# A change to a kernel

A Trainium2 kernel in raw Bass. Each change is traced through the code before it is run; then its result is given, and at the end why.

## The inputs

The reference program's inputs, by name, type and shape:

~~~text
x: float32 [8, 128, 512]
itok_B_0_23: int32 [8]
condB_coeffs: float32 [8]
L0_cond_W: float32 [512, 512]
L0_cond_b: float32 [512]
L0_cond_lora_As: float32 [32, 512, 16]
L0_cond_lora_Bs: float32 [32, 16, 512]
L0_attn_Wq: float32 [512, 4096]
L0_attn_Wk: float32 [512, 1024]
L0_attn_Wv: float32 [512, 1024]
L0_attn_Wo: float32 [4096, 512]
L0_attn_bo: float32 [512]
L0_ffn_gate_w: float32 [513, 3]
L0_ffn_gate_b: float32 [3]
L0_ffn_w1: float32 [3, 512, 512]
L0_ffn_b1: float32 [3, 512]
L0_ffn_w2: float32 [3, 512, 512]
L0_ffn_b2: float32 [3, 512]
~~~

## The kernel

This version passes the check below. Parts that the changes do not touch are left out, as marked.

~~~python
from contextlib import ExitStack
import concourse.bass as bass
from concourse import mybir
ALU = mybir.AluOpType
ACT = mybir.ActivationFunctionType
F32 = mybir.dt.float32
F32R = mybir.dt.float32r
I32 = mybir.dt.int32
AX_X = mybir.AxisListType.X
P = 128
B = 8
C = 512
KT = C // P
NG = 8
REP = 4
R = 16
LORA_SCALE = 2.0
NE = 3
VISION = int(P * 0.3)
ITEMS = NG * B
WA = C + 2 * P
HEADS = REP + 1
MASKED = -1e30
LOOP_FROM, LOOP_TO, UNROLL = 4, 56, 4
STEPS = ITEMS + 4
PREP_AT = ITEMS - 4
UNITS = [(0, 0), (1, 0), (0, 1), (1, 1), (2, 0), (2, 1)]
def live(m):
    return not isinstance(m, int) or 0 <= m < ITEMS
def reached(eng, sem, value):
    if not isinstance(value, int) or value > 0:
        eng.wait_ge(sem, value)
def tiles_in(n):
    j = 2 * (n - ITEMS - 1) if isinstance(n, int) else -1
    return (j, j + 1) if j >= 0 else ()
def steps(eng, step):
    for n in range(LOOP_FROM):
        step(n, n % UNROLL)
    with eng.Fori(LOOP_FROM // UNROLL, LOOP_TO // UNROLL, 1) as i:
        for u in range(UNROLL):
            step(i * UNROLL + u, u)
    for n in range(LOOP_TO, STEPS):
        step(n, n % UNROLL)
def adaln_attention_moe(nc, x, itok, coeffs, W, bias, lora_As, lora_Bs, Wq, Wk, Wv, Wo, bo,
                        gate_w, gate_b, w1, b1, w2, b2,
                        c_cos, c_sin, c_mask, c_ident, c_lora, c_mean, c_first, out):
    with ExitStack() as ctx:
        place = [16512]
        def sb(name, cols, dt=F32, at=None):
            start = place[0] if at is None else at
            if at is None:
                place[0] += (cols * 4 + 31) // 32 * 32
            return nc.alloc_sbuf_tensor_at(name, [P, cols], dt, offset=start)
        acc = sb("acc", B * C)
# ... lines 55 to 79 left out
        at_qkT = place[0]
        qkT = sb("qkT", HEADS * P)
        at_v = place[0]
        v_hi, v_lo = sb("v_hi", 4 * P, F32R), sb("v_lo", 4 * P, F32R)
        at_probs = place[0]
        probs = sb("probs", C)
        pT_hi, pT_lo = sb("pT_hi", C, F32R), sb("pT_lo", C, F32R)
        oT_hi, oT_lo = sb("oT_hi", C, F32R), sb("oT_lo", C, F32R)
        cos_t, sin_t = sb("cos_t", HEADS * P), sb("sin_t", HEADS * P)
        mask = sb("mask", P)
        neg_max, row_sum, row_inv = sb("neg_max", 8), sb("row_sum", 8), sb("row_inv", 8)
        at_cond = place[0]
        xT_hi, xT_lo = sb("xT_hi", KT * B * P, F32R), sb("xT_lo", KT * B * P, F32R)
        bo_bc = sb("bo_bc", C)
        W_sb = sb("W_sb", KT * C, at=at_wa + 4 * 4 * WA)
        u_hi = sb("u_hi", B * P, F32R, at=at_wa + 4 * 14 * WA)
        u_lo = sb("u_lo", B * P, F32R, at=at_wa + 4 * 4 * WA + 4 * KT * C)
        WT_hi = sb("WT_hi", KT * C, F32R, at=at_wo + 4 * 4 * C)
        WT_lo = sb("WT_lo", KT * C, F32R, at=at_wo + 4 * 12 * C)
        la_raw = sb("la_raw", B * KT * R, at=at_qkT)
        la_hi, la_lo = (sb(f"la_{i}", B * KT * R, F32R, at=at_v + 4 * i * C) for i in range(2))
        lb_raw = sb("lb_raw", C, at=at_probs)
        u_f = sb("u_f", B * P, at=at_probs + 4 * C)
        lb_hi, lb_lo = (sb(f"lb_{i}", C, F32R, at=at_probs + 4 * (3 + i) * C) for i in range(2))
        h2T_hi = sb("h2T_hi", KT * B * P, F32R, at=at_cond)
        h2T_lo = sb("h2T_lo", KT * B * P, F32R, at=at_cond + 4 * KT * B * P)
        square, even, low = ([sb(f"{name}{q}", C, at=at_hT + 4 * C * (2 * i + q)) for q in range(2)]
                             for i, name in enumerate(("square", "even", "low")))
        h2 = [sb(f"h2_{q}", C, at=at_cond + 8 * KT * B * P + 4 * C * q) for q in range(2)]
        h2_of = lambda r: h2[r % 2]
        late = [at_hT + 4 * C * 6]
        def sb_late(name, cols, dt=F32):
            late[0] += cols * 4
            assert late[0] <= at_cond
            return sb(name, cols, dt, at=late[0] - cols * 4)
# ... lines 115 to 118 left out
        psum = ctx.enter_context(nc.psum_tensor("psum", [P, 8 * 512], F32))
        def bank(i, lo=0, hi=512):
            return psum[:, i * 512 + lo:i * 512 + hi]
        Q_BANK, KV_BANK, T_BANK, H2_BANK, S_BANK, PT_BANK, PV_BANK, Y_BANK = range(8)
        DOWN_BANKS = (S_BANK, PT_BANK, T_BANK, H2_BANK)
        KT_AT = 2 * P
        def sem(name):
            return ctx.enter_context(nc.semaphore(name))
        s_x, s_W, s_lora = [sem(f"s_x{i}") for i in range(4)], sem("s_W"), sem("s_lora")
        s_ident, s_small, s_const = sem("s_ident"), sem("s_small"), sem("s_const")
        s_issue, s_b2, s_bias, s_lora_hl = sem("s_issue"), sem("s_b2"), sem("s_bias"), sem("s_lora_hl")
        s_raw_a = [sem("s_raw_a0"), sem("s_raw_a1")]
        s_raw_o = [sem("s_raw_o0"), sem("s_raw_o1")]
        s_wa_hi, s_wa_lo, s_wo_hi, s_wo_lo = sem("s_wa_hi"), sem("s_wa_lo"), sem("s_wo_hi"), sem("s_wo_lo")
        s_tr, s_tr_hi, s_tr_lo = sem("s_tr"), sem("s_tr_hi"), sem("s_tr_lo")
        s_u, s_uT, s_cond, s_hT, s_acc0 = sem("s_u"), sem("s_uT"), sem("s_cond"), sem("s_hT"), sem("s_acc0")
        s_prep0, s_gate = sem("s_prep0"), sem("s_gate")
        s_hs_hi, s_hs_lo, s_qkv, s_v_hi, s_v_lo = (sem("s_hs_hi"), sem("s_hs_lo"), sem("s_qkv"),
                                                   sem("s_v_hi"), sem("s_v_lo"))
        s_rot, s_qk, s_T, s_qkT, s_S = sem("s_rot"), sem("s_qk"), sem("s_T"), sem("s_qkT"), sem("s_S")
        s_masked, s_max, s_exp, s_inv, s_probs = (sem("s_masked"), sem("s_max"), sem("s_exp"),
                                                   sem("s_inv"), sem("s_probs"))
        s_PT, s_pT_hi, s_pT_lo = sem("s_PT"), sem("s_pT_hi"), sem("s_pT_lo")
        s_PV, s_oT_hi, s_oT_lo = sem("s_PV"), sem("s_oT_hi"), sem("s_oT_lo")
        s_Y, s_acc = sem("s_Y"), sem("s_acc")
        s_square, s_quad, s_even, s_poly, s_abs = (sem("s_square"), sem("s_quad"), sem("s_even"),
                                                   sem("s_poly"), sem("s_abs"))
        s_h2T, s_h2_hi, s_h2_lo, s_logit = sem("s_h2T"), sem("s_h2_hi"), sem("s_h2_lo"), sem("s_logit")
        s_gmax, s_gexp, s_rank, s_pick, s_link = (sem("s_gmax"), sem("s_gexp"), sem("s_rank"),
                                                  sem("s_pick"), sem("s_link"))
        s_up, s_act, s_a_hi, s_a_lo, s_down, s_moe = (sem("s_up"), sem("s_act"), sem("s_a_hi"),
                                                      sem("s_a_lo"), sem("s_down"), sem("s_moe"))
        s_gate_mm, s_gate_T = sem("s_gate_mm"), sem("s_gate_T")
        s_out = sem("s_out")
        s_link_pool = sem("s_link_pool")
        N_SMALL, N_CONST = 3, 9
        EXPERT0 = 4 * NG
        def load_a(eng, c, slot):
            reached(eng, s_wa_lo, c - 1)
            eng.sem_inc(s_issue, 1)
            to = raw_a[:, slot * WA:(slot + 1) * WA]
            if isinstance(c, int) and c >= EXPERT0:
                e, k = divmod(c - EXPERT0, KT)
                eng.dma_start(to[:, 0:C], w1[e, k * P:(k + 1) * P, :]).then_inc(s_raw_a[slot], 48)
                return
            rows, g = bass.ds((c & 3) * P, P), (c >> 2) & 7
            eng.dma_start(to[:, 0:C], Wq[rows, bass.ds(g * C, C)]).then_inc(s_raw_a[slot], 16)
            eng.dma_start(to[:, C:C + P], Wk[rows, bass.ds(g * P, P)]).then_inc(s_raw_a[slot], 16)
            eng.dma_start(to[:, C + P:WA], Wv[rows, bass.ds(g * P, P)]).then_inc(s_raw_a[slot], 16)
        def load_o(eng, c, slot):
            reached(eng, s_wo_lo, c - 1)
            eng.sem_inc(s_issue, 1)
            if isinstance(c, int) and c >= EXPERT0:
                e, k = divmod(c - EXPERT0, KT)
                src = w2[e, k * P:(k + 1) * P, :]
            else:
                src = Wo[bass.ds(c * P, P), :]
            eng.dma_start(raw_o[:, slot * C:(slot + 1) * C], src).then_inc(s_raw_o[slot], 16)
        def a_cols(c):
            return C if isinstance(c, int) and c >= EXPERT0 else WA
        def split_a_hi(c, slot):
            n = a_cols(c)
            nc.scalar.wait_ge(s_raw_a[slot], 24 * (c - slot) + 48)
            nc.scalar.copy(wa_hi[:, bass.ds((c & 7) * WA, n)],
                           raw_a[:, slot * WA:slot * WA + n]).then_inc(s_wa_hi, 1)
        def split_o_hi(c, slot):
            nc.scalar.wait_ge(s_raw_o[slot], 8 * (c - slot) + 16)
            nc.scalar.copy(wo_hi[:, bass.ds((c & 7) * C, C)],
                           raw_o[:, slot * C:(slot + 1) * C]).then_inc(s_wo_hi, 1)
        def split_a_lo(c, slot):
            n = a_cols(c)
            nc.gpsimd.wait_ge(s_wa_hi, c + 1)
            at = bass.ds((c & 7) * WA, n)
            nc.gpsimd.tensor_tensor(wa_lo[:, at], raw_a[:, slot * WA:slot * WA + n],
                                    wa_hi[:, at].bitcast(F32), ALU.subtract).then_inc(s_wa_lo, 1)
        def split_o_lo(c, slot):
            nc.gpsimd.wait_ge(s_wo_hi, c + 1)
            at = bass.ds((c & 7) * C, C)
            nc.gpsimd.tensor_tensor(wo_lo[:, at], raw_o[:, slot * C:(slot + 1) * C],
                                    wo_hi[:, at].bitcast(F32), ALU.subtract).then_inc(s_wo_lo, 1)
        def chunk_a(n):
            return (n >> 1) + 4
        def chunk_o(n):
            return ((n - 3) >> 1) + 4
# ... lines 203 to 208 left out
        PIECES = [(o, half) for half in range(2) for o in range(KT)]
        TURNS = [("x", b) for b in range(4)] + [("W", o) for o in range(4)] + [("x", b) for b in range(4, 8)]
        TURN_BANK = [0, 1, 2, 3, 4, 5, 6, 7, 6, 7, 6, 7]
        def turned(i, part):
            what, j = TURNS[i]
            if what == "x":
                return xT_v[part][:, :, j, :], bank(TURN_BANK[i]).rearrange("p (k t) -> p k t", k=KT)
            return (WT_hi, WT_lo)[part][:, j * C:(j + 1) * C], bank(TURN_BANK[i])
        def piece_bank(j):
            return j if j < 4 else Y_BANK if j % 2 == 0 else H2_BANK
        h2T_v = [t[:].rearrange("p (k b t) -> p k b t", k=KT, b=B) for t in (h2T_hi, h2T_lo)]
        cols = [0]
        def vec(n):
            cols[0] += n
            return router[:, cols[0] - n:cols[0]]
# ... lines 224 to 232 left out
        def over_e(v):
            return v.unsqueeze(2).to_broadcast([P, B, NE])
        def over_b(v):
            return v.unsqueeze(1).to_broadcast([P, B, NE])
        block = ctx.enter_context(nc.Block())
        @block.sync
        def _(sp):
            for i in range(4):
                sp.dma_start(acc[:, 2 * i * C:(2 * i + 2) * C].rearrange("p (b c) -> p b c", c=C),
                             x[2 * i:2 * i + 2].rearrange("b t c -> t b c")).then_inc(s_x[i], 16)
            for r in range(B):
                slot = sp.value_load(itok.unsqueeze(0)[:, r:r + 1], min_val=0, max_val=lora_As.shape[0] - 1)
                sp.dma_start(la_raw[:, r * KT * R:(r + 1) * KT * R],
                             lora_As[bass.ds(slot, 1)].rearrange("a (p c) r -> p (a c r)", c=KT)).then_inc(s_lora, 16)
                sp.dma_start(lb_raw[r * R:(r + 1) * R, :],
                             lora_Bs[bass.ds(slot, 1)].rearrange("a r o -> (a r) o")).then_inc(s_lora, 16)
            load_a(sp, 0, 0)
            load_a(sp, 1, 1)
            for to, src in (
                    (cos_t[:], c_cos), (sin_t[:], c_sin), (mask[:], c_mask), (bo_bc[:], bo.partition_broadcast(P)),
                    (coef[:], coeffs.partition_broadcast(P)), (mean_w[:], c_mean), (first_row[:], c_first),
                    (gate_ratio[:], gate_w[C].partition_broadcast(P)), (gate_bias[:], gate_b.partition_broadcast(P))):
                sp.dma_start(to, src).then_inc(s_const, 16)
            for c in range(2, 4):
                load_a(sp, c, c % 2)
            for c in range(4):
                load_o(sp, c, c % 2)
            def step(n, u):
                if isinstance(n, int) and n >= ITEMS:
                    load_a(sp, EXPERT0 + 4 + n - ITEMS, n % 2)
                elif u % 2 == 0:
                    load_a(sp, chunk_a(n), u // 2)
                if u % 2 == 1 and (not isinstance(n, int) or n >= 3):
                    load_o(sp, chunk_o(n), 1 - u // 2)
            steps(sp, step)
            for load, c in ((load_o, 37), (load_a, 40), (load_a, 41), (load_o, 38), (load_o, 39), (load_o, 40),
                            (load_o, 41), (load_a, 42), (load_a, 43), (load_o, 42), (load_o, 43)):
                load(sp, c, c % 2)
            for r in range(B):
                sp.wait_ge(s_moe, 16 + r + 1)
                sp.dma_start(out[r], acc[:, r * C:(r + 1) * C]).then_inc(s_out, 16)
            sp.wait_ge(s_out, 16 * B)
        @block.scalar
        def _(act):
            act.dma_start(ident[:], c_ident).then_inc(s_ident, 16)
            act.dma_start(W_sb[:].rearrange("p (o i) -> p o i", o=KT),
                          W.rearrange("(o p) i -> p o i", p=P)).then_inc(s_W, 16)
            for to, src in (
                    (bias_rows[0:KT, :], bias.rearrange("(k p) -> k p", p=P)), (lora_pick[:], c_lora),
                    (bias_rows[KT:KT + NE * KT, :], b1.rearrange("e (k p) -> (e k) p", p=P))):
                act.dma_start(to, src).then_inc(s_small, 16)
            def turn(i):
                act.wait_ge(s_tr, i + 1)
                act.copy(*turned(i, 0)).then_inc(s_tr_hi, 1)
            def cond_out(j):
                o, half = PIECES[j]
                act.wait_ge(s_cond, j + 1)
                act.activation(hT_v[:, 4 * half:4 * half + 4, o, :],
                               bank(piece_bank(j)).rearrange("p (b t) -> p b t", b=4),
                               ACT.Identity, bias=bias_col[:, o:o + 1]).then_inc(s_hT, 1)
            for i in range(8):
                turn(i)
            for c in range(2):
                split_a_hi(c, c % 2)
            for i in range(8, 10):
                turn(i)
            act.wait_ge(s_bias, 2)
            for j in range(4):
                cond_out(j)
            for i in range(10, 12):
                turn(i)
            for c in range(2, 4):
                split_a_hi(c, c % 2)
            def stage_h(m, u):
                reached(act, s_qkv, m - 1)
                if isinstance(m, int) and m in (0, 4):
                    act.wait_ge(s_hT, m + 4)
                act.copy(hs_hi[:, u % 2 * C:(u % 2 + 1) * C], hT[:, bass.ds((m & 7) * C, C)]).then_inc(s_hs_hi, 1)
            stage_h(0, 0)
            for c in range(4):
                split_o_hi(c, c % 2)
            act.wait_ge(s_const, 16 * N_CONST)
            def step(n, u):
                if live(n - 3):
                    act.wait_ge(s_PV, n - 2)
                    reached(act, s_Y, n - 3)
                    act.copy(oT_hi[:], bank(PV_BANK)).then_inc(s_oT_hi, 1)
                if live(n - 1):
                    act.wait_ge(s_T, n)
                    reached(act, s_S, n - 1)
                    act.copy(qkT[:, 0:C], bank(T_BANK))
                    act.copy(qkT[:, C:], bank(KV_BANK, KT_AT, KT_AT + P)).then_inc(s_qkT, 1)
                if isinstance(n, int) and PREP_AT + 1 < n:
                    h2T_evacuate(n - PREP_AT - 2)
                if live(n + 1):
                    stage_h(n + 1, u + 1)
                if isinstance(n, int) and n >= ITEMS:
                    split_a_hi(EXPERT0 + 4 + n - ITEMS, n % 2)
                elif u % 2 == 0:
                    split_a_hi(chunk_a(n), u // 2)
                if isinstance(n, int) and n == STEPS - 1:
                    act.wait_ge(s_Y, ITEMS)
                if u % 2 == 1 and (not isinstance(n, int) or n >= 3):
                    split_o_hi(chunk_o(n), 1 - u // 2)
                if live(n):
                    act.wait_ge(s_qkv, n + 1)
                    reached(act, s_PV, n - 3)
                    act.copy(v_hi[:, u * P:(u + 1) * P], bank(KV_BANK, P, 2 * P)).then_inc(s_v_hi, 1)
                if live(n - 2):
                    act.wait_ge(s_PT, n - 1)
                    reached(act, s_PV, n - 2)
                    act.copy(pT_hi[:], bank(PT_BANK)).then_inc(s_pT_hi, 1)
                if isinstance(n, int) and n == 0:
                    cond_out(4)
                    cond_out(5)
                if isinstance(n, int) and PREP_AT <= n:
                    terms(n - PREP_AT)
                if live(n - 1):
                    act.wait_ge(s_max, n)
                    q = (u + 1) % 2
                    for r in range(REP):
                        col = q * REP + r
                        ins = act.activation(probs[:, r * P:(r + 1) * P], probs[:, r * P:(r + 1) * P], ACT.Exp,
                                             bias=neg_max[:, col:col + 1], accum_out=row_sum[:, col:col + 1])
                    ins.then_inc(s_exp, 1)
                if isinstance(n, int) and n in (1, 2):
                    cond_out(5 + n)
                for j in tiles_in(n - 1):
                    expert(j)
            def terms(r):
                q = r % 2
                act.wait_ge(s_acc, ITEMS - B + r + 1)
                reached(act, s_poly, r - 1)
                act.wait_ge(s_hs_lo, PREP_AT + 2)
                act.activation(square[q][:], acc[:, r * C:(r + 1) * C], ACT.Square).then_inc(s_square, 1)
                reached(act, s_h2T, r - 1)
                reached(act, s_abs, r - 1)
                act.wait_ge(s_square, r + 1)
                for to, i in ((h2_of(r), 5), (even[q], 4), (low[q], 0)):
                    act.activation(to[:], square[q][:], ACT.Identity,
                                   scale=coef[:, i + 2:i + 3], bias=coef[:, i:i + 1]).then_inc(s_quad, 1)
            def h2T_evacuate(r):
                act.wait_ge(s_h2T, r + 1)
                act.copy(h2T_v[0][:, :, r, :], bank(H2_BANK).rearrange("p (k t) -> p k t", k=KT)).then_inc(s_h2_hi, 1)
                act.activation(magnitude[:], h2_of(r)[:], ACT.Abs, accum_out=rs[:, r:r + 1]).then_inc(s_abs, 1)
            def gate_evacuate(half):
                act.wait_ge(s_gate_mm, half + 1)
                act.copy(gate_T[0:8, half * C:(half + 1) * C], bank(PV_BANK)[0:8]).then_inc(s_gate_T, 1)
            def expert(j):
                e, f = UNITS[j // 4][0], j % 4
                act.wait_ge(s_up, j + 1)
                reached(act, s_a_hi, j - 1)
                reached(act, s_a_lo, j - 1)
                func = (ACT.Tanh, ACT.Gelu, ACT.Silu)[e]
                act.activation(a_f[:, j % 2 * C:(j % 2 + 1) * C], bank(j % 2), func,
                               bias=bias_col[:, KT + e * KT + f:KT + e * KT + f + 1]).then_inc(s_act, 1)
# ... lines 389 to 411 left out
        def _(dve):
            links = [0]
            def link(ins):
                links[0] += 1
                ins.then_inc(s_link, 1)
                dve.wait_ge(s_link, links[0])
            dve.memset(gate_raw[:], 0.0).then_inc(s_prep0, 1)
            def turn(i):
                dve.wait_ge(s_tr_hi, i + 1)
                to, bank_i = turned(i, 1)
                dve.tensor_tensor(to, bank_i, turned(i, 0)[0].bitcast(F32), ALU.subtract).then_inc(s_tr_lo, 1)
            for i in range(8):
                turn(i)
# ... lines 425 to 428 left out
            dve.tensor_tensor(la_v[1], la_raw_v, la_v[0].bitcast(F32), ALU.subtract)
            dve.tensor_tensor(lb_lo[:], lb_raw[:], lb_hi[:].bitcast(F32), ALU.subtract).then_inc(s_lora_hl, 1)
            dve.wait_ge(s_bias, 1)
            dve.tensor_copy(bias_col[:], bank(5, 0, KT + NE * KT)).then_inc(s_bias, 1)
            dve.wait_ge(s_small, 16 * N_SMALL)
            def own_adapter(half):
                dve.wait_ge(s_u, half + 1)
                at = slice(half * C, (half + 1) * C)
                link(dve.tensor_tensor(u_f[:, at].rearrange("p (b t) -> p b t", b=4),
                                       bank(4 + half).rearrange("p (b t) -> p b t", b=4),
                                       lora_pick[:, 4 * half:4 * half + 4].unsqueeze(2).to_broadcast([P, 4, P]),
                                       ALU.mult))
                link(dve.tensor_copy(u_hi[:, at], u_f[:, at]))
                dve.tensor_tensor(u_lo[:, at], u_f[:, at], u_hi[:, at].bitcast(F32), ALU.subtract).then_inc(s_uT, 1)
            own_adapter(0)
            for i in range(8, 12):
                turn(i)
            own_adapter(1)
            dve.wait_ge(s_gate, 16)
            gate_hl_v = gate_hl[:].rearrange("p (k s n) -> p k s n", k=KT, s=2)
            gate_v = gate_raw[:].rearrange("p (k n) -> p k n", k=KT)
            link(dve.tensor_copy(gate_hl_v[:, :, 0, :], gate_v))
            dve.tensor_tensor(gate_hl_v[:, :, 1, :], gate_v, gate_hl_v[:, :, 0, :].bitcast(F32), ALU.subtract)
            def stage_h(m, u):
                dve.wait_ge(s_hs_hi, m + 1)
                dve.tensor_tensor(hs_lo[:, u % 2 * C:(u % 2 + 1) * C], hT[:, bass.ds((m & 7) * C, C)],
                                  hs_hi[:, u % 2 * C:(u % 2 + 1) * C].bitcast(F32), ALU.subtract).then_inc(s_hs_lo, 1)
            stage_h(0, 0)
            dve.wait_ge(s_const, 16 * N_CONST)
            def step(n, u):
                if live(n - 4):
                    dve.wait_ge(s_Y, n - 3)
                    if isinstance(n, int) and n == 4:
                        dve.wait_ge(s_acc0, 1)
                    row = acc[:, bass.ds(((n - 4) & 7) * C, C)]
                    dve.tensor_tensor(row, bank(Y_BANK), row, ALU.add).then_inc(s_acc, 1)
                if live(n - 3):
                    dve.wait_ge(s_oT_hi, n - 2)
                    dve.tensor_tensor(oT_lo[:], bank(PV_BANK), oT_hi[:].bitcast(F32), ALU.subtract).then_inc(s_oT_lo, 1)
                if live(n - 2):
                    q = u % 2
                    dve.wait_ge(s_exp, n - 1)
                    reached(dve, s_probs, n - 3)
                    dve.reciprocal(row_inv[:, q * REP:(q + 1) * REP], row_sum[:, q * REP:(q + 1) * REP]).then_inc(s_inv, 1)
                if isinstance(n, int) and PREP_AT + 1 < n:
                    h2T_evacuate(n - PREP_AT - 2)
                if live(n + 1):
                    stage_h(n + 1, u + 1)
                if live(n):
                    dve.wait_ge(s_v_hi, n + 1)
                    dve.tensor_tensor(v_lo[:, u * P:(u + 1) * P], bank(KV_BANK, P, 2 * P),
                                      v_hi[:, u * P:(u + 1) * P].bitcast(F32), ALU.subtract).then_inc(s_v_lo, 1)
                    reached(dve, s_qk, n)
                    dve.tensor_tensor(rot_c[:], psum[:, 0:HEADS * P], cos_t[:], ALU.mult)
                    dve.tensor_tensor(rot_s[:].rearrange("p (m two) -> p m two", two=2), swap,
                                      sin_t[:].rearrange("p (m two) -> p m two", two=2), ALU.mult).then_inc(s_rot, 1)
                if live(n - 2):
                    dve.wait_ge(s_pT_hi, n - 1)
                    dve.tensor_tensor(pT_lo[:], bank(PT_BANK), pT_hi[:].bitcast(F32), ALU.subtract).then_inc(s_pT_lo, 1)
                if live(n - 1):
                    q = (u + 1) % 2
                    dve.wait_ge(s_S, n)
                    reached(dve, s_PT, n - 1)
                    scores = probs[:].rearrange("p (r s) -> p r s", r=REP)
                    dve.tensor_tensor(scores, bank(S_BANK).rearrange("p (r s) -> p r s", r=REP),
                                      mask[:].unsqueeze(1).to_broadcast([P, REP, P]), ALU.add).then_inc(s_masked, 1)
                    dve.wait_ge(s_masked, n)
                    reached(dve, s_exp, n - 2)
                    dve.tensor_reduce(neg_max[:, q * REP:(q + 1) * REP], scores, AX_X, ALU.max,
                                      negate=True).then_inc(s_max, 1)
                if isinstance(n, int) and PREP_AT < n:
                    both_halves(n - PREP_AT - 1)
                if isinstance(n, int) and PREP_AT <= n:
                    odd_half(n - PREP_AT)
                for j in tiles_in(n - 1):
                    expert_hi(j)
            def odd_half(r):
                q, to = r % 2, h2_of(r)[:]
                dve.wait_ge(s_quad, 3 * r + 1)
                link(dve.tensor_tensor(to, to, square[q][:], ALU.mult))
                link(dve.scalar_tensor_tensor(out=to, in0=to, scalar=coef[:, 3:4], in1=square[q][:],
                                              op0=ALU.add, op1=ALU.mult))
                link(dve.scalar_tensor_tensor(out=to, in0=to, scalar=coef[:, 1:2], in1=acc[:, r * C:(r + 1) * C],
                                              op0=ALU.add, op1=ALU.mult))
            def both_halves(r):
                to = h2_of(r)[:]
                dve.wait_ge(s_even, r + 1)
                dve.tensor_tensor(to, to, even[r % 2][:], ALU.add).then_inc(s_poly, 1)
            def h2T_evacuate(r):
                dve.wait_ge(s_h2_hi, r + 1)
                dve.tensor_tensor(h2T_v[1][:, :, r, :], bank(H2_BANK).rearrange("p (k t) -> p k t", k=KT),
                                  h2T_v[0][:, :, r, :].bitcast(F32), ALU.subtract).then_inc(s_h2_lo, 1)
            def expert_hi(j):
                dve.wait_ge(s_act, j + 1)
                reached(dve, s_down, 4 * (j // 4 - 1))
                dve.tensor_copy(a_hl[j // 4 % 2][0][:, j % 4 * C:(j % 4 + 1) * C], a_f[:, j % 2 * C:(j % 2 + 1) * C]).then_inc(s_a_hi, 1)
            def route():
# ... lines 526 to 558 left out
                tt(g_t3, g_t3, g_rank[:, 0], ALU.add)
                dve.tensor_scalar(g_rank[:, 1], g_t3, -1.0, 1.0, ALU.mult, ALU.add).then_inc(s_rank, 1)
                tt(g_den, g_top, g_snd, ALU.add)
                link(dve.tensor_scalar(g_den, g_den, 1e-8, None, ALU.add))
# ... lines 563 to 570 left out
            def add_bias(j):
                e, r = UNITS[j // 4][0], 4 * UNITS[j // 4][1] + j % 4
                row = acc[:, r * C:(r + 1) * C]
                link(dve.scalar_tensor_tensor(out=row, in0=b2_bc[:, e * C:(e + 1) * C],
                                              scalar=chosen[:, r * NE + e:r * NE + e + 1], in1=row,
                                              op0=ALU.mult, op1=ALU.add))
            def add_expert(j):
                e, r = UNITS[j // 4][0], 4 * UNITS[j // 4][1] + j % 4
                row = acc[:, r * C:(r + 1) * C]
                dve.wait_ge(s_down, j + 1)
                dve.scalar_tensor_tensor(out=row, in0=bank(DOWN_BANKS[j % 4]),
                                         scalar=chosen[:, r * NE + e:r * NE + e + 1], in1=row,
                                         op0=ALU.mult, op1=ALU.add).then_inc(s_moe, 1)
                dve.wait_ge(s_moe, j + 1)
            steps(dve, step)
# ... lines 586 to 600 left out
                        expert_hi(4 * (i + 2) + t)
        @block.gpsimd
        def _(pool):
            pool.wait_ge(s_prep0, 1)
            pool.dma_start(gate_raw[:].rearrange("p (k n) -> p k n", k=KT)[:, :, 0:NE],
                           gate_w[0:C].rearrange("(k p) n -> p k n", p=P)).then_inc(s_gate, 16)
            pool.dma_start(b2_bc[:], b2.rearrange("e c -> (e c)").partition_broadcast(P)).then_inc(s_b2, 16)
            for c in range(4):
                split_a_lo(c, c % 2)
            pool.wait_ge(s_const, 16 * N_CONST)
            pool.wait_ge(s_tr, len(TURNS))
            acc_v = acc[:].rearrange("p (b c) -> p b c", b=B)
            pool.tensor_tensor(acc_v, acc_v, bo_bc[:].unsqueeze(1).to_broadcast([P, B, C]), ALU.add).then_inc(s_acc0, 1)
            for c in range(4):
                split_o_lo(c, c % 2)
            def step(n, u):
                if live(n - 2):
                    q = u % 2
                    pool.wait_ge(s_inv, n - 1)
                    v = probs[:].rearrange("p (r s) -> p r s", r=REP)
                    pool.tensor_tensor(v, v, row_inv[:, q * REP:(q + 1) * REP].unsqueeze(2).to_broadcast([P, REP, P]),
                                       ALU.mult).then_inc(s_probs, 1)
                if isinstance(n, int) and PREP_AT < n:
                    even_half(n - PREP_AT - 1)
                if live(n):
                    pool.wait_ge(s_rot, n + 1)
                    reached(pool, s_T, n)
                    pool.tensor_tensor(qk[:], rot_c[:], rot_s[:], ALU.add).then_inc(s_qk, 1)
                if isinstance(n, int) and n >= ITEMS:
                    split_a_lo(EXPERT0 + 4 + n - ITEMS, n % 2)
                elif u % 2 == 0:
                    split_a_lo(chunk_a(n), u // 2)
                if u % 2 == 1 and (not isinstance(n, int) or n >= 3):
                    split_o_lo(chunk_o(n), 1 - u // 2)
                for j in tiles_in(n - 1):
                    expert_lo(j)
            def even_half(r):
                to, y = even[r % 2][:], square[r % 2][:]
                pool.wait_ge(s_quad, 3 * r + 3)
                pool.tensor_tensor(to, to, y, ALU.mult).then_inc(s_link_pool, 1)
                pool.wait_ge(s_link_pool, 2 * r + 1)
                pool.tensor_tensor(to, to, y, ALU.mult).then_inc(s_link_pool, 1)
                pool.wait_ge(s_link_pool, 2 * r + 2)
                pool.tensor_tensor(to, to, low[r % 2][:], ALU.add).then_inc(s_even, 1)
            def expert_lo(j):
                pool.wait_ge(s_a_hi, j + 1)
                a_hi, a_lo = a_hl[j // 4 % 2]
                at = slice(j % 4 * C, (j % 4 + 1) * C)
                pool.tensor_tensor(a_lo[:, at], a_f[:, j % 2 * C:(j % 2 + 1) * C],
                                   a_hi[:, at].bitcast(F32), ALU.subtract).then_inc(s_a_lo, 1)
            steps(pool, step)
# ... lines 652 to 666 left out
        def _(pe):
            def three(to, pairs, first=True, last=True):
                for i, (s_h, s_l, m_h, m_l) in enumerate(pairs):
                    pe.matmul(to, s_h, m_h, start=first and i == 0, stop=False)
                    pe.matmul(to, s_h, m_l, start=False, stop=False)
                    ins = pe.matmul(to, s_l, m_h, start=False, stop=last and i == len(pairs) - 1)
                return ins
            def turn(i):
                what, j = TURNS[i]
                if what == "x":
                    pe.wait_ge(s_x[j // 2], 16)
                else:
                    pe.wait_ge(s_W, 16)
                if i >= 8:
                    pe.wait_ge(s_tr_lo, i - 1)
                for k in range(KT):
                    src = x_v[:, j, k, :] if what == "x" else W_v[:, k, j, :]
                    ins = pe.transpose(bank(TURN_BANK[i], k * P, (k + 1) * P), src, ident[:])
                ins.then_inc(s_tr, 1)
            def x_half(k, half):
                at = slice(k * B * P + half * C, k * B * P + (half + 1) * C)
                return xT_hi[:, at], xT_lo[:, at]
            def adapters(half):
                ins = three(bank(4 + half), [(la_hi[:, k * P:(k + 1) * P], la_lo[:, k * P:(k + 1) * P], *x_half(k, half))
                                             for k in range(KT)])
                ins.then_inc(s_u, 1)
            def cond_base(j):
                o, half = PIECES[j]
                w = [slice(k * C + o * P, k * C + (o + 1) * P) for k in range(KT)]
                three(bank(piece_bank(j)), [(WT_hi[:, w[k]], WT_lo[:, w[k]], *x_half(k, half)) for k in range(KT)],
                      last=False)
            def cond_lora(j):
                o, half = PIECES[j]
                pe.wait_ge(s_uT, half + 1)
                at = slice(half * C, (half + 1) * C)
                three(bank(piece_bank(j)), [(lb_hi[:, o * P:(o + 1) * P], lb_lo[:, o * P:(o + 1) * P],
                                             u_hi[:, at], u_lo[:, at])], first=False).then_inc(s_cond, 1)
            def cond_piece(j):
                pe.wait_ge(s_hT, j - 1)
                cond_base(j)
                cond_lora(j)
            pe.wait_ge(s_ident, 16)
            for i in range(8):
                turn(i)
            pe.wait_ge(s_tr_lo, 8)
            for j in range(4):
                cond_base(j)
            pe.wait_ge(s_small, 16 * N_SMALL)
            n_bias = KT + NE * KT
            pe.transpose(bank(5, 0, n_bias), bias_rows[0:n_bias, :], ident[0:n_bias, 0:n_bias]).then_inc(s_bias, 1)
            pe.wait_ge(s_lora_hl, 1)
            adapters(0)
            turn(8)
            turn(9)
            for j in range(4):
                cond_lora(j)
            turn(10)
            turn(11)
            pe.wait_ge(s_tr_lo, 12)
            pe.wait_ge(s_bias, 2)
            adapters(1)
            pe.wait_ge(s_const, 16 * N_CONST)
            def transposes(m, u):
                pe.wait_ge(s_qk, m + 1)
                for r in range(HEADS):
                    to = bank(T_BANK, r * P, (r + 1) * P) if r < REP else bank(KV_BANK, KT_AT, KT_AT + P)
                    ins = pe.transpose(to, qk[:, r * P:(r + 1) * P], ident[:])
                ins.then_inc(s_T, 1)
            def project(n, u):
                pe.wait_ge(s_hs_lo, n + 1)
                pe.wait_ge(s_wa_lo, (n >> 3) * 4 + 4)
                q = u % 2 * C
                half = ((n >> 3) & 1) * (4 * WA)
                h = [(hs_hi[:, q + k * P:q + (k + 1) * P], hs_lo[:, q + k * P:q + (k + 1) * P]) for k in range(KT)]
                three(bank(Q_BANK), [(*h[k], wa_hi[:, bass.ds(half + k * WA, C)], wa_lo[:, bass.ds(half + k * WA, C)])
                                     for k in range(KT)])
                reached(pe, s_qkT, n)
                three(bank(KV_BANK, 0, 2 * P),
                      [(*h[k], wa_hi[:, bass.ds(half + k * WA + C, 2 * P)],
                        wa_lo[:, bass.ds(half + k * WA + C, 2 * P)]) for k in range(KT)]).then_inc(s_qkv, 1)
            def probs_transposes(m):
                pe.wait_ge(s_probs, m + 1)
                reached(pe, s_pT_lo, m)
                for r in range(REP):
                    ins = pe.transpose(bank(PT_BANK, r * P, (r + 1) * P), probs[:, r * P:(r + 1) * P], ident[:])
                ins.then_inc(s_PT, 1)
            def scores(m):
                pe.wait_ge(s_qkT, m + 1)
                reached(pe, s_masked, m)
                for r in range(REP):
                    ins = pe.matmul(bank(S_BANK, r * P, (r + 1) * P), qkT[:, r * P:(r + 1) * P],
                                    qkT[:, C:C + P], start=True, stop=True)
                ins.then_inc(s_S, 1)
            def output(m):
                pe.wait_ge(s_oT_lo, m + 1)
                pe.wait_ge(s_wo_lo, (m >> 3) * 4 + 4)
                reached(pe, s_acc, m)
                half = ((m >> 3) & 1) * (4 * C)
                three(bank(Y_BANK), [(oT_hi[:, r * P:(r + 1) * P], oT_lo[:, r * P:(r + 1) * P],
                                      wo_hi[:, bass.ds(half + r * C, C)], wo_lo[:, bass.ds(half + r * C, C)])
                                     for r in range(REP)]).then_inc(s_Y, 1)
            def values(m, u):
                pe.wait_ge(s_pT_lo, m + 1)
                reached(pe, s_oT_lo, m)
                v = slice(u % 4 * P, (u % 4 + 1) * P)
                three(bank(PV_BANK), [(v_hi[:, v], v_lo[:, v], pT_hi[:], pT_lo[:])]).then_inc(s_PV, 1)
            def h2_transposes(r):
                h2 = h2_of(r)
                pe.wait_ge(s_poly, r + 1)
                reached(pe, s_h2_lo, r)
                for k in range(KT):
                    ins = pe.transpose(bank(H2_BANK, k * P, (k + 1) * P), h2[:, k * P:(k + 1) * P], ident[:])
                ins.then_inc(s_h2T, 1)
            def step(n, u):
                if live(n - 1):
                    transposes(n - 1, u)
                if live(n):
                    project(n, u)
                if live(n - 2):
                    probs_transposes(n - 2)
                if live(n - 1):
                    scores(n - 1)
                if isinstance(n, int) and n < 3:
                    for j in ((4, 5), (6,), (7,))[n]:
                        cond_piece(j)
                if live(n - 3):
                    output(n - 3)
                if live(n - 2):
                    values(n - 2, u + 2)
                if isinstance(n, int) and PREP_AT < n:
                    h2_transposes(n - PREP_AT - 1)
                for j in tiles_in(n):
                    up(j)
            def gate_products(half):
                pe.wait_ge(s_h2_lo, 4 * half + 4)
                reached(pe, s_gate_T, half)
                for k in range(KT):
                    at = slice(k * B * P + half * C, k * B * P + (half + 1) * C)
                    pe.matmul(bank(PV_BANK)[0:8], gate_hl[:, 8 * k:8 * k + 8], h2T_hi[:, at], start=(k == 0), stop=False)
                    ins = pe.matmul(bank(PV_BANK)[0:8], gate_hl[:, 8 * k:8 * k + 8], h2T_lo[:, at],
                                    start=False, stop=(k == KT - 1))
                ins.then_inc(s_gate_mm, 1)
            def up(j):
                (e, half), f = UNITS[j // 4], j % 4
                pe.wait_ge(s_h2_lo, 4 * half + 4)
                pe.wait_ge(s_wa_lo, EXPERT0 + 4 * e + 4)
                reached(pe, s_act, j - 1)
                w = [(e % 2 * 4 + k) * WA + f * P for k in range(KT)]
                h = [k * B * P + half * C for k in range(KT)]
                three(bank(j % 2), [(wa_hi[:, w[k]:w[k] + P], wa_lo[:, w[k]:w[k] + P],
                                     h2T_hi[:, h[k]:h[k] + C], h2T_lo[:, h[k]:h[k] + C])
                                    for k in range(KT)]).then_inc(s_up, 1)
            def down(j):
                i, t = j // 4, j % 4
                e = UNITS[i][0]
                pe.wait_ge(s_a_lo, 4 * i + 4)
                pe.wait_ge(s_wo_lo, EXPERT0 + 4 * e + 4)
                reached(pe, s_moe, j - 3)
                a_hi, a_lo = a_hl[i % 2]
                a = [f * C + t * P for f in range(KT)]
                w = [(e % 2 * 4 + f) * C for f in range(KT)]
                three(bank(DOWN_BANKS[j % 4]), [(a_hi[:, a[f]:a[f] + P], a_lo[:, a[f]:a[f] + P],
                                              wo_hi[:, w[f]:w[f] + C], wo_lo[:, w[f]:w[f] + C])
                                             for f in range(KT)]).then_inc(s_down, 1)
            steps(pe, step)
            gate_products(0)
            up(6)
            h2_transposes(7)
            up(7)
            gate_products(1)
            down(0)
            pe.wait_ge(s_gate_T, 2)
            for r in range(B):
                pe.transpose(bank(PV_BANK, 8 * r, 8 * r + 8), gate_T[0:8, r * P:(r + 1) * P], ident[0:8, 0:8])
            pe.wait_ge(s_abs, B)
# ... lines 842 to 853 left out
_INS = ['x', 'itok_B_0_23', 'condB_coeffs', 'L0_cond_W', 'L0_cond_b', 'L0_cond_lora_As', 'L0_cond_lora_Bs',
# ... lines 855 to 875 left out
def kernel(**inputs):
    import numpy as np
    import concourse.bacc as bacc
    from concourse.bass_utils import run_bass_kernel_spmd
    nc = bacc.Bacc("TRN2", target_bir_lowering=False, num_devices=1)
    arrays = {f"in_{name}": np.ascontiguousarray(inputs[name]) for name in _INS} | constants()
    args = [nc.dram_tensor(name, a.shape, mybir.dt.from_np(a.dtype), kind="ExternalInput").ap()
            for name, a in arrays.items()]
    out = nc.dram_tensor("out", (B, P, C), F32, kind="ExternalOutput").ap()
    adaln_attention_moe(nc, *args, out)
    r = run_bass_kernel_spmd(nc, [arrays], core_ids=[0])
    return r.results[0]["out"]
~~~

## The check

Each version is built for the chip and then run in the instruction-level simulator with its race detector on. The run must end, and the outputs must be finite and agree with the reference within bounds. A version can fail by a data race, a semaphore race, a deadlock, NaN or inf, wrong values, a read of memory that it has not written, or a refusal by the build. The simulator fills memory that was never written with NaN and refuses most reads of bytes that still belong to an earlier tile.

## Change 1, to the kernel above

~~~diff
--- before.py
+++ after.py
@@ -125,7 +125,7 @@
         def sem(name):
             return ctx.enter_context(nc.semaphore(name))
         s_x, s_W, s_lora = [sem(f"s_x{i}") for i in range(4)], sem("s_W"), sem("s_lora")
-        s_ident, s_small, s_const = sem("s_ident"), sem("s_small"), sem("s_const")
+        s_ident, s_small, s_const, s_late = sem("s_ident"), sem("s_small"), sem("s_const"), sem("s_late")
         s_issue, s_b2, s_bias, s_lora_hl = sem("s_issue"), sem("s_b2"), sem("s_bias"), sem("s_lora_hl")
         s_raw_a = [sem("s_raw_a0"), sem("s_raw_a1")]
         s_raw_o = [sem("s_raw_o0"), sem("s_raw_o1")]
@@ -151,11 +151,12 @@
         s_gate_mm, s_gate_T = sem("s_gate_mm"), sem("s_gate_T")
         s_out = sem("s_out")
         s_link_pool = sem("s_link_pool")
-        N_SMALL, N_CONST = 3, 9
+        N_SMALL, N_CONST, N_LATE = 3, 4, 5
         EXPERT0 = 4 * NG
         def load_a(eng, c, slot):
-            reached(eng, s_wa_lo, c - 1)
-            eng.sem_inc(s_issue, 1)
+            if not isinstance(c, int) or c >= 2:
+                eng.wait_ge(s_wa_lo, c - 1)
+                eng.sem_inc(s_issue, 1)
             to = raw_a[:, slot * WA:(slot + 1) * WA]
             if isinstance(c, int) and c >= EXPERT0:
                 e, k = divmod(c - EXPERT0, KT)
@@ -166,8 +167,9 @@
             eng.dma_start(to[:, C:C + P], Wk[rows, bass.ds(g * P, P)]).then_inc(s_raw_a[slot], 16)
             eng.dma_start(to[:, C + P:WA], Wv[rows, bass.ds(g * P, P)]).then_inc(s_raw_a[slot], 16)
         def load_o(eng, c, slot):
-            reached(eng, s_wo_lo, c - 1)
-            eng.sem_inc(s_issue, 1)
+            if not isinstance(c, int) or c >= 2:
+                eng.wait_ge(s_wo_lo, c - 1)
+                eng.sem_inc(s_issue, 1)
             if isinstance(c, int) and c >= EXPERT0:
                 e, k = divmod(c - EXPERT0, KT)
                 src = w2[e, k * P:(k + 1) * P, :]
@@ -246,22 +248,21 @@
                              lora_As[bass.ds(slot, 1)].rearrange("a (p c) r -> p (a c r)", c=KT)).then_inc(s_lora, 16)
                 sp.dma_start(lb_raw[r * R:(r + 1) * R, :],
                              lora_Bs[bass.ds(slot, 1)].rearrange("a r o -> (a r) o")).then_inc(s_lora, 16)
-            load_a(sp, 0, 0)
-            load_a(sp, 1, 1)
+            load_a(sp, 2, 0)
+            load_a(sp, 3, 1)
+            load_o(sp, 0, 0)
+            load_o(sp, 1, 1)
             for to, src in (
-                    (cos_t[:], c_cos), (sin_t[:], c_sin), (mask[:], c_mask), (bo_bc[:], bo.partition_broadcast(P)),
                     (coef[:], coeffs.partition_broadcast(P)), (mean_w[:], c_mean), (first_row[:], c_first),
                     (gate_ratio[:], gate_w[C].partition_broadcast(P)), (gate_bias[:], gate_b.partition_broadcast(P))):
-                sp.dma_start(to, src).then_inc(s_const, 16)
-            for c in range(2, 4):
-                load_a(sp, c, c % 2)
-            for c in range(4):
-                load_o(sp, c, c % 2)
+                sp.dma_start(to, src).then_inc(s_late, 16)
             def step(n, u):
                 if isinstance(n, int) and n >= ITEMS:
                     load_a(sp, EXPERT0 + 4 + n - ITEMS, n % 2)
                 elif u % 2 == 0:
                     load_a(sp, chunk_a(n), u // 2)
+                if isinstance(n, int) and n < 2:
+                    load_o(sp, n + 2, n)
                 if u % 2 == 1 and (not isinstance(n, int) or n >= 3):
                     load_o(sp, chunk_o(n), 1 - u // 2)
             steps(sp, step)
@@ -292,6 +293,11 @@
                                ACT.Identity, bias=bias_col[:, o:o + 1]).then_inc(s_hT, 1)
             for i in range(8):
                 turn(i)
+            load_a(act, 0, 0)
+            load_a(act, 1, 1)
+            for to, src in ((cos_t[:], c_cos), (sin_t[:], c_sin), (mask[:], c_mask),
+                            (bo_bc[:], bo.partition_broadcast(P))):
+                act.dma_start(to, src).then_inc(s_const, 16)
             for c in range(2):
                 split_a_hi(c, c % 2)
             for i in range(8, 10):
@@ -299,19 +305,16 @@
             act.wait_ge(s_bias, 2)
             for j in range(4):
                 cond_out(j)
-            for i in range(10, 12):
-                turn(i)
-            for c in range(2, 4):
-                split_a_hi(c, c % 2)
             def stage_h(m, u):
                 reached(act, s_qkv, m - 1)
                 if isinstance(m, int) and m in (0, 4):
                     act.wait_ge(s_hT, m + 4)
                 act.copy(hs_hi[:, u % 2 * C:(u % 2 + 1) * C], hT[:, bass.ds((m & 7) * C, C)]).then_inc(s_hs_hi, 1)
             stage_h(0, 0)
-            for c in range(4):
-                split_o_hi(c, c % 2)
-            act.wait_ge(s_const, 16 * N_CONST)
+            for c in range(2, 4):
+                split_a_hi(c, c % 2)
+            for i in range(10, 12):
+                turn(i)
             def step(n, u):
                 if live(n - 3):
                     act.wait_ge(s_PV, n - 2)
@@ -345,6 +348,8 @@
                 if isinstance(n, int) and n == 0:
                     cond_out(4)
                     cond_out(5)
+                    split_o_hi(0, 0)
+                    split_o_hi(1, 1)
                 if isinstance(n, int) and PREP_AT <= n:
                     terms(n - PREP_AT)
                 if live(n - 1):
@@ -357,10 +362,13 @@
                     ins.then_inc(s_exp, 1)
                 if isinstance(n, int) and n in (1, 2):
                     cond_out(5 + n)
+                    split_o_hi(1 + n, (1 + n) % 2)
                 for j in tiles_in(n - 1):
                     expert(j)
             def terms(r):
                 q = r % 2
+                if r == 0:
+                    act.wait_ge(s_late, 16 * N_LATE)
                 act.wait_ge(s_acc, ITEMS - B + r + 1)
                 reached(act, s_poly, r - 1)
                 act.wait_ge(s_hs_lo, PREP_AT + 2)
@@ -441,9 +449,8 @@
                 link(dve.tensor_copy(u_hi[:, at], u_f[:, at]))
                 dve.tensor_tensor(u_lo[:, at], u_f[:, at], u_hi[:, at].bitcast(F32), ALU.subtract).then_inc(s_uT, 1)
             own_adapter(0)
-            for i in range(8, 12):
-                turn(i)
-            own_adapter(1)
+            turn(8)
+            turn(9)
             dve.wait_ge(s_gate, 16)
             gate_hl_v = gate_hl[:].rearrange("p (k s n) -> p k s n", k=KT, s=2)
             gate_v = gate_raw[:].rearrange("p (k n) -> p k n", k=KT)
@@ -454,12 +461,15 @@
                 dve.tensor_tensor(hs_lo[:, u % 2 * C:(u % 2 + 1) * C], hT[:, bass.ds((m & 7) * C, C)],
                                   hs_hi[:, u % 2 * C:(u % 2 + 1) * C].bitcast(F32), ALU.subtract).then_inc(s_hs_lo, 1)
             stage_h(0, 0)
+            turn(10)
+            turn(11)
+            own_adapter(1)
             dve.wait_ge(s_const, 16 * N_CONST)
             def step(n, u):
                 if live(n - 4):
                     dve.wait_ge(s_Y, n - 3)
                     if isinstance(n, int) and n == 4:
-                        dve.wait_ge(s_acc0, 1)
+                        dve.wait_ge(s_acc0, 4)
                     row = acc[:, bass.ds(((n - 4) & 7) * C, C)]
                     dve.tensor_tensor(row, bank(Y_BANK), row, ALU.add).then_inc(s_acc, 1)
                 if live(n - 3):
@@ -504,6 +514,8 @@
                     expert_hi(j)
             def odd_half(r):
                 q, to = r % 2, h2_of(r)[:]
+                if r == 0:
+                    dve.wait_ge(s_late, 16 * N_LATE)
                 dve.wait_ge(s_quad, 3 * r + 1)
                 link(dve.tensor_tensor(to, to, square[q][:], ALU.mult))
                 link(dve.scalar_tensor_tensor(out=to, in0=to, scalar=coef[:, 3:4], in1=square[q][:],
@@ -607,12 +619,12 @@
             pool.dma_start(b2_bc[:], b2.rearrange("e c -> (e c)").partition_broadcast(P)).then_inc(s_b2, 16)
             for c in range(4):
                 split_a_lo(c, c % 2)
-            pool.wait_ge(s_const, 16 * N_CONST)
-            pool.wait_ge(s_tr, len(TURNS))
-            acc_v = acc[:].rearrange("p (b c) -> p b c", b=B)
-            pool.tensor_tensor(acc_v, acc_v, bo_bc[:].unsqueeze(1).to_broadcast([P, B, C]), ALU.add).then_inc(s_acc0, 1)
-            for c in range(4):
-                split_o_lo(c, c % 2)
+            def add_bo(n):
+                pool.wait_ge(s_const, 16 * N_CONST)
+                pool.wait_ge(s_tr, len(TURNS))
+                rows = acc[:, 2 * n * C:(2 * n + 2) * C].rearrange("p (b c) -> p b c", b=2)
+                pool.tensor_tensor(rows, rows, bo_bc[:].unsqueeze(1).to_broadcast([P, 2, C]),
+                                   ALU.add).then_inc(s_acc0, 1)
             def step(n, u):
                 if live(n - 2):
                     q = u % 2
@@ -632,6 +644,10 @@
                     split_a_lo(chunk_a(n), u // 2)
                 if u % 2 == 1 and (not isinstance(n, int) or n >= 3):
                     split_o_lo(chunk_o(n), 1 - u // 2)
+                if isinstance(n, int) and n < 4:
+                    for c in ((0, 1), (2,), (3,), ())[n]:
+                        split_o_lo(c, c % 2)
+                    add_bo(n)
                 for j in tiles_in(n - 1):
                     expert_lo(j)
             def even_half(r):
@@ -722,10 +738,6 @@
                 cond_lora(j)
             turn(10)
             turn(11)
-            pe.wait_ge(s_tr_lo, 12)
-            pe.wait_ge(s_bias, 2)
-            adapters(1)
-            pe.wait_ge(s_const, 16 * N_CONST)
             def transposes(m, u):
                 pe.wait_ge(s_qk, m + 1)
                 for r in range(HEADS):
@@ -786,6 +798,10 @@
                     probs_transposes(n - 2)
                 if live(n - 1):
                     scores(n - 1)
+                if isinstance(n, int) and n == 0:
+                    pe.wait_ge(s_tr_lo, len(TURNS))
+                    pe.wait_ge(s_bias, 2)
+                    adapters(1)
                 if isinstance(n, int) and n < 3:
                     for j in ((4, 5), (6,), (7,))[n]:
                         cond_piece(j)
@@ -829,6 +845,7 @@
                                               wo_hi[:, w[f]:w[f] + C], wo_lo[:, w[f]:w[f] + C])
                                              for f in range(KT)]).then_inc(s_down, 1)
             steps(pe, step)
+            pe.wait_ge(s_late, 16 * N_LATE)
             gate_products(0)
             up(6)
             h2_transposes(7)
~~~

### Trace

1. The hunks in order:
- Semaphores: adds `s_late`; the constants become `N_CONST=4`, `N_LATE=5`.
- `load_a`/`load_o`: `wait_ge` and the `s_issue` increment happen only for c >= 2.
- SP: prologue is load_a 2,3, load_o 0,1, then five constants on `s_late`; steps 0 and 1 issue load_o(2), load_o(3).
- ACT prologue: issues load_a 0,1 and four `s_const` DMAs after turns 0..7; turns 10,11 and splits 2,3 move behind `stage_h(0, 0)`; the `s_const` wait goes.
- ACT steps: split_o_hi 0,1 in step 0, 2 in step 1, 3 in step 2; `terms(0)` waits `s_late`.
- DVE: turns 10,11 and `own_adapter(1)` move behind `stage_h(0, 0)`; `s_acc0` wait becomes 4; `odd_half(0)` waits `s_late`.
- Pool: `add_bo(n)` adds two rows of `acc` in each of steps 0..3, with split_o_lo 0..3 spread over steps 0..2.
- PE: waits on `s_tr_lo`, `s_bias`, `s_const` and `adapters(1)` leave the prologue; `adapters(1)` runs in step 0 after `project(0)`; `s_late` is awaited before `gate_products(0)`.

2. Do the raw_a loads deadlock? ACT passes turns 0..7, which need only x, W and ident through PE, then issues chunks 0 and 1. `split_a_hi(0)` waits `s_raw_a[0]` 48. Pool raises `s_wa_lo` to 1, SP's load_a(2) passes, and split_a_hi(2) waits 24*2+48 = 96. Chunk 4 waits `s_wa_lo` 3 and its split waits 144, three loads of 48. Loads into one slot, though from two queues, are separated by the earlier full count. Counts agree.

3. Does the raw_o chain close? load_o(0), load_o(1) have no wait and fresh slots. SP step 0 load_o(2) waits `s_wo_lo` 1, which Pool raises in step 0 after ACT's split_o_hi(0) at the end of its `n == 0` block. SP step 1 load_o(3) waits 2, and SP step 2 load_a(5) stands behind it; Pool's step 0 supplies both. At step 3, load_o(4) waits 3 and split_o_hi(4) waits 8*4+16 = 48, again three loads. PE `output(0)` in step 3 waits `s_wo_lo` 4, supplied by Pool step 2. No cycle.

4. Can the startup order of PE, ACT and DVE lock? PE turn(10) waits `s_tr_lo` 9 and turn(11) waits 10, both from DVE turns 8,9, which are still early. ACT cond_out 0..3 need `s_cond` 4, hence `s_uT` 1 from own_adapter(0). ACT stage_h(0) gives `s_hs_hi` 1, DVE gives `s_hs_lo` 1. `project(0)` then waits `s_wa_lo` 4, which ACT's splits 2,3 feed. `adapters(1)` waits `s_tr_lo` 12, from DVE turns 10,11 behind ACT turns 10,11. DVE `own_adapter(1)` waits `s_u` 2 from `adapters(1)`. PE `cond_lora(4)` waits `s_uT` 2. The chain runs through.

5. PSUM banks in that interval: `project(0)` writes banks 0 and 1, evacuated by cond_out(0), cond_out(1) before ACT's stage_h(0), which precedes `s_hs_lo` 1. `adapters(1)` writes bank 5, whose bias columns were read before `s_bias` 2. Piece 4 writes bank 7, after `s_tr_lo` 12. These close.

6. Who else uses the SBUF operands of the moved `adapters(1)`? It reads `la_hi[:, k*P:(k+1)*P]` and `la_lo` for k = 0..3. They are placed by `at=at_v + 4 * i * C`, and `v_hi`, `v_lo` are the 4*P = 512 columns allocated at `at_v`. So `la_hi` is byte for byte `v_hi`, and `la_lo` is `v_lo`.

7. For `v_lo`: DVE step 0 writes it after its own prologue, where `own_adapter(1)` waits `s_u` 2, the completion of `adapters(1)`. That half is ordered.

8. For `v_hi`: ACT step 0 executes
`act.wait_ge(s_qkv, n + 1)`, that is 1, then `act.copy(v_hi[:, u * P:(u + 1) * P], bank(KV_BANK, P, 2 * P))` with u = 0, columns 0..127. `reached(act, s_PV, -3)` emits nothing. `s_qkv` becomes 1 at the last matmul of `project(0)`, which PE now issues before `adapters(1)`. So this write waits only for work ahead of the read of `la_hi[:, 0:128]` (k = 0, the stationary operand of two matmuls).

9. Does another ACT wait cover it? Before the copy ACT has met `s_tr` 12 (PE prologue), `s_cond` 4 (PE prologue), `s_bias` 2, `s_raw_a[0]` 144 (SP, after `s_wa_lo` 3), and `stage_h(1, 1)` whose `reached` value is 0. None follows `s_u` 2. The first later one that does is cond_out(4), waiting `s_cond` 5, placed after the v_hi copy. Before the change `adapters(1)` was ahead of `project(0)` in PE program order, and the Trainium skill says matmuls complete in program order, so `s_qkv` 1 covered it; that cover is gone. The Trainium skill also says engines run independently and meet only at semaphores.

10. Is it only a narrow possibility? After `s_qkv` 1, ACT may start its copy at once while PE issues 12 matmuls of 512 columns. The pair lacks an ordering path on every schedule. If the copy lands first, the adapter products for rows 4..7 also take wrong k = 0 weights.

11. The remaining moves: `add_bo(n)` waits `s_const` 64 and `s_tr` 12, so x is already transposed; DVE's first `acc` write waits `s_acc0` 4. WT_hi/WT_lo share wo chunks 4..7, first written in step 3, after ACT's cond_out(7) in step 2. u_lo and u_hi share wa chunks 6,7, first written in step 4. cos, sin and mask are read by DVE after its `s_const` 64; coef by ACT and DVE after `s_late` 80. These close; placement of the smaller constants is left out.

12. Weighing: no deadlock, count or legality fault appears. The forecast is a data race in step 0: ACT's write of `v_hi` columns 0..127 against PE's read of `la_hi` in `adapters(1)`, with wrong values as a possible consequence ranked below it.

Verdict before the run: it fails with a data race (chance of passing: 4 in 100).

### Result

The version failed with a data race.

~~~text
RaceCondition: Single-core race (core 0)
WRITE(v_hi_79) without proper synchronization with prior op READ(la_0_101) which is PE instruction #147, but this WRITE is only synchronized with PE instructions through #145.
Prior Instruction I-2655 :  PE Matmult out=[dt.float32@psum_set+2560:[[4096, 128], [1, 512]]] in=[dt.float32r@xT_lo_93_set+512:[[4096, 128], [1, 512]], dt.float32r@la_0_101_set:[[512, 128], [1, 128]]] start_tensor_calc=False stop_tensor_calc=False tile_size=(128, 128) tile_position=(0, 0) 
Current Instruction I-579 : ACT TensorCopy wait:S[s_qkv]>=1 out=[dt.float32r@v_hi_79_set:[[512, 128], [1, 128]]] in=[dt.float32@psum_set+640:[[4096, 128], [1, 128]]]  update:S[s_v_hi]++1
~~~

## Trying a fix

Step 8 found this fault. PE #145 is the last matmul of `project(0)`, which the ACT write's `s_qkv` wait covers; #147 is the second matmul of `adapters(1)`, reading `la_0_101` into bank 5. A repair must make ACT wait for `s_u` 2.

~~~diff
--- before.py
+++ after.py
@@ -340,4 +340,6 @@
                 if live(n):
                     act.wait_ge(s_qkv, n + 1)
+                    if isinstance(n, int) and n == 0:
+                        act.wait_ge(s_u, 2)
                     reached(act, s_PV, n - 3)
                     act.copy(v_hi[:, u * P:(u + 1) * P], bank(KV_BANK, P, 2 * P)).then_inc(s_v_hi, 1)
~~~

`s_u` reaches 2 only when the last matmul of `adapters(1)` completes, so every read of `la_hi` precedes the copy. PE gets there through `s_tr_lo` 12 and `s_bias` 2, which need only ACT turns already executed and DVE's prologue, so no cycle forms. `v_lo` has its order from `own_adapter(1)`. Later overlays are ordered by `s_cond` 8. The remaining risk is a second fault resting on left-out placements, which looks small. Chance of passing: 90 in 100.

The patched version passed the check.

The run confirms that the wait on `s_u` 2 orders the copy; the patched version was not run on a chip. The patch cures the fault. It gives up only the overlap of step 0's `v_hi` copy with `adapters(1)`, since `cond_out(4)` waits for it anyway. "must make ACT wait for `s_u` 2" is too strong: `s_uT` 2 would serve, and so would other bytes for `la_hi`. "Later overlays are ordered by `s_cond` 8" is too broad: in step 2 ACT copies into `pT_hi`, on the bytes of the first half of `u_f`, before `cond_out(7)` waits for `s_cond` 8. That copy is ordered by `s_cond` 4, which follows `s_uT` 1.

## Why change 1 failed

The rule is in the code and the message: a wait covers PE work only up to its increment. Before the change, `adapters(1)` preceded `project(0)` in PE's program, so `s_qkv` 1 covered its reads. A chip would be exposed too: the Trainium skill ("Trainium Architecture — The Big Picture") says that engines synchronise only through semaphores, so batch rows 4..7 could get wrong adapter products (not run).

The trace in hindsight. The forecast was right. Steps 6, 8 and 9 decided it and hold: the shared bytes at `at_v`, then ACT's waits, none of which follows `s_u` 2 before the copy.

Recounted: 24*2+48 = 96, 8*4+16 = 48, 12 adapter matmuls, `s_const` 64, `s_late` 80.

Step 11's overlaps with `wa` and `wo` chunks rest on allocations that are left out. The patched version keeps the rest of the change, so under the check its deadlock and count doubts are settled; on a chip they are not run.

To carry over. When an access is moved later on its engine past an instruction whose semaphore others wait on, list every tile that shares its bytes. Check that each conflicting access that must come after it is still ordered after it, by its own wait, by an earlier wait on its engine or through other semaphores.
